# A change to a kernel

A Trainium2 kernel in raw Bass. Each change is traced through the code before it is run; then its result is given, and at the end why.

## The inputs

From the reference program:

~~~python
kernel_name = 'mk_macaron_d1_jaxref_r8_d4f7f5'
_drawn_inputs = setup_inputs
def setup_inputs(seed: int=0):
    np.random.seed(seed)
    _w = jnp.asarray
    def _L0_attn_setup():
        import jax, jax.numpy as jnp
        import numpy as np
        import math
        N_HEADS = 16
        def _rope_cache(seq_len, head_dim, dtype):
            half = head_dim // 2
            inv_freq = 1.0 / 10000.0 ** (jnp.arange(half, dtype=jnp.float32) / half)
            t = jnp.arange(seq_len, dtype=jnp.float32)
            freqs = jnp.einsum('t,f->tf', t, inv_freq)
            cos = jnp.repeat(jnp.cos(freqs), 2, axis=-1).astype(dtype)
            sin = jnp.repeat(jnp.sin(freqs), 2, axis=-1).astype(dtype)
            return (cos, sin)
        def _rotate_half(x):
            x1 = x[..., ::2]
            x2 = x[..., 1::2]
            return jnp.stack((-x2, x1), axis=-1).reshape(x.shape)
        key = jax.random.key(seed)
        ks = jax.random.split(key, 5)
        B, T, D = (2, 256, 256)
        s = 1.0 / math.sqrt(D)
        return {'x': jax.random.normal(ks[0], (B, T, D), dtype=jnp.float32), 'Wq': jax.random.normal(ks[1], (D, D), dtype=jnp.float32) * s, 'Wk': jax.random.normal(ks[2], (D, D), dtype=jnp.float32) * s, 'Wv': jax.random.normal(ks[3], (D, D), dtype=jnp.float32) * s, 'Wo': jax.random.normal(ks[4], (D, D), dtype=jnp.float32) * s}
    _L0_attn_in = _L0_attn_setup()
    def _L0_ffn_setup():
        import jax, jax.numpy as jnp
        import numpy as np
        HIDDEN = 256
        INTER = 704
        B, S = (2, 256)
        def _ternary(key, shape):
            return jax.random.randint(key, shape, -1, 2).astype(jnp.float32)
        key = jax.random.key(seed)
        ks = jax.random.split(key, 7)
        x = jax.random.normal(ks[0], (B, S, HIDDEN), dtype=jnp.float32)
        gate_w = _ternary(ks[1], (INTER, HIDDEN))
        up_w = _ternary(ks[2], (INTER, HIDDEN))
        down_w = _ternary(ks[3], (HIDDEN, INTER))
        gate_s = jax.random.uniform(ks[4], (INTER,), minval=0.01, maxval=0.1, dtype=jnp.float32)
        up_s = jax.random.uniform(ks[5], (INTER,), minval=0.01, maxval=0.1, dtype=jnp.float32)
        down_s = jax.random.uniform(ks[6], (HIDDEN,), minval=0.01, maxval=0.1, dtype=jnp.float32)
        return {'x': x, 'gate_w': gate_w, 'up_w': up_w, 'down_w': down_w, 'gate_s': gate_s, 'up_s': up_s, 'down_s': down_s}
    _L0_ffn_in = _L0_ffn_setup()
    _d = {'L0_attn_x': _L0_attn_in['x'], 'L0_attn_Wq': _L0_attn_in['Wq'], 'L0_attn_Wk': _L0_attn_in['Wk'], 'L0_attn_Wv': _L0_attn_in['Wv'], 'L0_attn_Wo': _L0_attn_in['Wo'], 'L0_ffn_gate_w': _L0_ffn_in['gate_w'], 'L0_ffn_up_w': _L0_ffn_in['up_w'], 'L0_ffn_down_w': _L0_ffn_in['down_w'], 'L0_ffn_gate_s': _L0_ffn_in['gate_s'], 'L0_ffn_up_s': _L0_ffn_in['up_s'], 'L0_ffn_down_s': _L0_ffn_in['down_s']}
    _x0 = _d['L0_attn_x']
    _d['L0_attn_x'] = jax.random.normal(jax.random.fold_in(jax.random.key(seed), 1), (4, 1024, 256), dtype=_x0.dtype)
    del _x0
    return _d
def setup_inputs(seed=0):
    import zlib
    import numpy as np
    out = dict(_drawn_inputs(seed))
    spreads = {}
    factors = {}
    for name, (base, spread) in spreads.items():
        noise = np.random.default_rng([zlib.crc32(name.encode()), seed]).standard_normal(out[name].shape)
        drawn = base * np.exp(spread * noise) if base else spread * noise
        out[name] = jnp.asarray(drawn.astype(out[name].dtype))
    for name, factor in factors.items():
        out[name] = (out[name] * factor).astype(out[name].dtype)
    return out
~~~

## The kernel

This version passes the check below. Parts that the changes do not touch are left out, as marked.

~~~python
from contextlib import ExitStack
import numpy as np
import concourse.bass as bass
from concourse import mybir
from concourse.alu_op_type import AluOpType as ALU
F32 = mybir.dt.float32
F32R = mybir.dt.float32r
BF16 = mybir.dt.bfloat16
ACT = mybir.ActivationFunctionType
AX = mybir.AxisListType.X
P = 128
B, T, D = 4, 1024, 256
H, HD = 16, 16
INTER = 704
NT = B * T // P
BT = T // P
NI = 6
GUW = 2 * INTER
NG = 4
LAG = 1
# ... lines 21 to 31 left out
    def wait(self, *toks):
        for tok in toks:
            if tok is None:
                continue
            sem, val = tok
            if self.seen.get(sem, 0) < val:
                self.seen[sem] = val
                self.ops.append((None, sem, val))
    def do(self, fn, sem=None, by=1, general=False):
        self.ops.append((fn, sem, by) if not general else (fn, sem, by, True))
        if sem is not None:
            sem.n += by
            return (sem, sem.n)
        return None
    def mark(self):
        return len(self.ops)
# ... lines 48 to 58 left out
class Ring:
    def __init__(self, bufs):
        self.bufs = bufs
        self.free = [[] for _ in bufs]
        self.at = -1
    def take(self):
        self.at = (self.at + 1) % len(self.bufs)
        return self.at, self.bufs[self.at], self.free[self.at]
def macaron(nc, x_in, wgu, wd, wqkv, wo, gsc, usc, dsc, ident_in, cos_in, sin_in, strip_in, out):
    ctx = ExitStack()
    with ctx:
        mem_base = 16512
        cursor = [mem_base]
        def place(name, shape, dt=F32, at=None):
            size = int(np.prod(shape[1:])) * (2 if dt == BF16 else 4)
            off = cursor[0] if at is None else at
            t = nc.alloc_sbuf_tensor_at(name, list(shape), dt, offset=off)
            if at is None:
                cursor[0] = (off + size + 31) // 32 * 32
                assert cursor[0] <= 229344, (name, cursor[0])
            return t
        sems = {}
        def sem(name):
            if name not in sems:
                sems[name] = Sem(ctx.enter_context(nc.semaphore(name)))
            return sems[name]
        PE, DVE, ACTE, POOL, SP = Queue(), Queue(), Queue(), Queue(), Queue()
        tn, ve, sc, gp = nc.tensor, nc.vector, nc.scalar, nc.gpsimd
        psum = ctx.enter_context(nc.psum_tensor("psum", [P, 8, 512], F32))
        X = place("X", [P, NT, D])
        IDT = place("IDT", [P, P])
# ... lines 90 to 92 left out
        DS = place("DS", [P, D])
        GS = place("GS", [P, NI])
        US = place("US", [P, NI])
# ... lines 96 to 98 left out
        FS = place("FS", [1, 1])
        FLAG = place("FLAG", [1, 2], mybir.dt.int32)
        WQH = place("WQH", [P, 2, 768], F32R)
# ... lines 102 to 108 stand in the diff
            toks = [(s, s.n) for s in sems.values() if s.n]
            for q in (PE, DVE, ACTE, POOL, SP):
                q.wait(*toks)
        def load(name, dst, src):
            return SP.do(lambda: nc.sync.dma_start(dst, src), sem(name), 16)
# ... lines 114 to 117 left out
        def banks(*ids):
            r = Ring([psum[:, i, :] for i in ids])
            r.free = [psfree[i] for i in ids]
            return r
        def release(free, *toks):
            free[:] = [t for t in toks if t is not None]
        def layernorm_stats(tiles, ST, MV, VE, RS, free, tag):
            n = len(tiles)
            DVE.wait(*free)
            for i, t in enumerate(tiles):
                DVE.wait(xtok[t])
                a = DVE.do(lambda i=i, t=t: ve.bn_stats(ST[:, i, :], X[:, t, :]), sem("dve_bn" + tag))
            DVE.wait(a)
            for i in range(n):
                a = DVE.do(lambda i=i: ve.bn_aggr(MV[:, i, :], ST[:, i, :]), sem("dve_bn" + tag))
            DVE.wait(a)
            v = DVE.do(lambda: ve.tensor_scalar(VE[:, 0:n], MV[:, 0:n, 1], EPS, None, ALU.add), sem("dve_var" + tag))
            POOL.wait(v, nh_tok)
            return POOL.do(lambda: gp.tensor_tensor(RS[:, 0:n], VE[:, 0:n], NH[:, 0:n], ALU.pow), sem("pool_rstd" + tag))
        def normalise(i, t, XN, MV, RS, rstd, tag):
            DVE.wait(rstd)
            return DVE.do(lambda: ve.tensor_scalar(XN[:, i, :], X[:, t, :], MV[:, i, 0:1], RS[:, i:i + 1],
# ... lines 140 to 151 stand in the diff
            d = DVE.do(lambda: ve.tensor_scalar(FL[:, 2:4], FL[:, 0:2], 0.0, None, ALU.not_equal), sem("dve_flag"))
            PE.wait(d, nh_tok)
            bank, free = psum[:, 6, :], psfree[6]
            PE.wait(*free)
            t = PE.do(lambda: tn.matmul(bank[0:1, 0:2], ONE[:, 0:1], FL[:, 2:4], start=True, stop=True), sem("pe_flag"))
            DVE.wait(t)
            d = DVE.do(lambda: ve.tensor_reduce(out=FS[0:1, 0:1], in_=bank[0:1, 0:2], axis=AX, op=ALU.add), sem("dve_flag"))
            release(free, d)
            DVE.wait(d)
# ... lines 161 to 228 stand in the diff
            hl_tok, hh_tok = {}, {}
            st_free = []
            xn_tok = {}
            rstd = {}
            def ln_stats(c):
# ... lines 234 to 246 stand in the diff
                        PE.wait(xn_tok[c, i])
                        tok = PE.do(lambda kt=kt, i=i, bank=bank: tn.transpose(
# ... lines 249 to 267 stand in the diff
                return tok
            def gate_up(c, i):
                _, gb, gfree = gu.take()
                gt = up_matmuls(c, 2 * P * i, gb, gfree)
                if i < 5:
                    _, ub, ufree = gu.take()
                    ut = up_matmuls(c, 2 * P * i + P, ub, ufree)
                    gp_, up_ = slice(0, P), slice(0, P)
                else:
                    ub, ut = gb, gt
# ... lines 278 to 297 stand in the diff
                if i == 5:
                    gu_tok[c] = ut
            def down(c, pr):
                _, bank, free = dn.take()
                PE.wait(*free)
                for tt in range(2):
# ... lines 304 to 311 stand in the diff
                                start=(n == 0), stop=(n == 17)), sem("pe_dn" + tag) if last else None,
                                general=w is WDL)
# ... lines 314 to 320 stand in the diff
                release(free, d)
                t = 4 * c + 2 * pr
                POOL.wait(d, xn_tok[c, 3])
                a = POOL.do(lambda: gp.tensor_tensor(X[:, t:t + 2, :], X[:, t:t + 2, :], t2[:, :, :], ALU.add),
                            sem("pool_x" + tag))
                release(tfree, a)
                xtok[t] = xtok[t + 1] = a
# ... lines 328 to 410 stand in the diff
            np_free, nm_free = {0: [], 1: []}, {0: [], 1: []}
            nm_dma = {}
            def qkv_steps(b, pr):
                t0 = BT * b + 2 * pr
                tiles = [t0, t0 + 1]
                s = {}
                def stats():
                    s["rstd"] = layernorm_stats(tiles, ST, MV, VE, RS, st_free, "_a")
# ... lines 419 to 428 stand in the diff
                    PE.wait(*free)
                    tok = product(bank, i, 0, 512, k, hi, lo, WQH, WQL, wq_tok)
                    t = 2 * pr + i
                    DVE.wait(tok, tab, *t1_free)
# ... lines 433 to 439 stand in the diff
                    for g in range(NG):
                        POOL.wait(*r_read.get(NG * b + g - 6, []))
                    POOL.wait(d)
# ... lines 443 to 449 stand in the diff
                                dst[:, :, :, e0], v1[:, :, :, e0], v2[:, :, :, e1], ALU.add), sem("pool_r"))
                    release(t1_free, r)
                    r_tok[b, pr] = r
                def val():
                    k, hi, lo, lfree = s["lh"]
                    _, bank, free = misc.take()
                    PE.wait(*free)
# ... lines 457 to 463 stand in the diff
                    release(free, v_tok[b])
                return [stats, norm, turn, lambda: qk(0), lambda: qk(1), val]
            def lhs_parts(src, ready, done):
                _, bank, free = misc.take()
                k, _, lfree = lh.take()
                PE.wait(ready, *free)
# ... lines 470 to 477 left out
                ACTE.wait(tok, *lfree)
                hi = ACTE.do(lambda: sc.activation(LH[k][:, :, :, :], b4, ACT.Copy), sem("act_lh"))
# ... lines 480 to 484 left out
            def product(dst, i, col, n, k, hi, lo, wh, wl, wtok):
                m = 0
                PE.wait(*wtok)
                for kt in range(2):
                    for x, w, need in ((LH, wh, hi), (LL, wh, lo), (LH, wl, hi)):
                        PE.wait(need)
# ... lines 491 to 495 left out
            def stack_steps(gr, half):
                b, g = divmod(gr, NG)
                s = {}
                GH, GL, g_read = GH2[half], GL2[half], g_free[half]
                def turn():
                    _, bank, free = misc.take()
                    PE.wait(r_tok[b, 2 * half], r_tok[b, 2 * half + 1], *free)
                    for i in range(4):
                        src = R[gr % 6][:, 4 * half + i, :, :].rearrange("p a n -> p (a n)")
                        tok = PE.do(lambda i=i, src=src: tn.transpose(bank[:, i * P:(i + 1) * P], src, IDT[:, :]),
                                    sem("pe_zT") if i == 3 else None)
                    r_read.setdefault(gr, []).append(tok)
                    ACTE.wait(tok, *g_read)
                    hi = ACTE.do(lambda: sc.activation(GH[:, :], bank, ACT.Copy), sem("act_gh"))
                    DVE.wait(hi, *g_read)
                    lo = DVE.do(lambda: ve.tensor_tensor(GL[:, :], bank, f32(GH[:, :]), ALU.subtract), sem("dve_gl"))
                    release(free, lo)
                    s["parts"] = hi, lo
                def move():
# ... lines 515 to 517 left out
                    for slot, (qs, ks) in enumerate(((GH, GH), (GH, GL), (GL, GH))):
                        for p in range(2):
                            o = 32 * slot
                            todo.append((q[o:o + 32, p, n], qs[32 * p:32 * p + 32, :]))
                            for hh in range(2):
                                i, o = 64 + 32 * p + 16 * hh, 32 * slot + 16 * hh
                                todo.append((k[o:o + 16, p, hh, n], ks[i:i + 16, :]))
# ... lines 525 to 531 stand in the diff
                    release(g_read, *toks)
                    qk_tok[gr, half] = toks
                return [turn, move]
            g_free = [[], []]
            def max_steps(gr):
                q, k = Q[gr % 2], K[gr % 2]
                np_, nm = NP[gr % 2], NM[gr % 2]
                def score(t, ch, h):
                    c2 = t // 4
                    p, hh = divmod(h, 2)
                    n = 512 if ch < c2 else (t % 4 + 1) * P
                    nn = max(n, 256)
                    _, bank, free = sm.take()
                    PE.wait(*qk_tok[gr, ch], *qk_tok[gr, c2], *free)
# ... lines 546 to 553 left out
                    else:
                        DVE.wait(tab)
# ... lines 556 to 605 left out
            def units(gr):
                return [(gr, c2, j) for c2 in range(2) for j in range(4 * c2 + 4)]
            def expo_steps(u):
# ... lines 609 to 616 left out
                def head(h):
                    p, hh = divmod(h, 2)
                    _, bank, free = st.take()
                    PE.wait(nm_dma[gr, c2], *qk_tok[gr, c2], *qk_tok[gr, j // 4], *free)
                    tok = PE.do(lambda: tn.matmul(
                        bank[:, base:512], kk[0:100, p, hh, j * P:(j + 1) * P],
                        q[0:100, p, 512 * c2 + base:512 * c2 + 512], start=True, stop=True), sem("pe_st"))
                    ACTE.wait(tok, *pt_free[k])
# ... lines 625 to 627 left out
                    if h == 3:
# ... lines 629 to 632 left out
                        if d >= 0:
                            POOL.wait(e)
# ... lines 635 to 640 left out
            def weigh(done):
                (gr, c2, j), k, skip, n, e = done
                b, g = divmod(gr, NG)
                if j == 0:
                    _, bank, free = ob.take()
# ... lines 646 to 652 stand in the diff
                    v = V[b % 2][:, j, col:col + 32]
                    tok = PE.do(lambda h=h, v=v: tn.matmul(
# ... lines 655 to 658 left out
                if last:
                    ACTE.wait(tok, *os_free)
                    o_tok[gr, c2] = ACTE.do(lambda: sc.activation(OS[:, :], bank, ACT.Copy), sem("act_o"))
                    release(free, o_tok[gr, c2])
            os_free, rc_free = [], []
            o_tok = {}
            def divide(gr, c2):
                b, g = divmod(gr, NG)
                _, bank, free = misc.take()
                PE.wait(o_tok[gr, c2], *free)
# ... lines 669 to 674 left out
                r = DVE.do(lambda: ve.reciprocal(RC[:, :], v[:, :, 16]), sem("dve_rc"))
                DVE.wait(r, *on_free[b % 2])
# ... lines 677 to 688 left out
                def turn():
                    dst = []
                    s["lh"] = lhs_parts(lambda i, kt: ON[b % 2][:, t + i, kt * P:(kt + 1) * P], on_tok[b], dst)
                    release(on_free[b % 2], *dst)
# ... lines 693 to 709 left out
            def spread(steps, a, z):
                return [(a + (z - a) * (i + 0.5) / len(steps), f) for i, f in enumerate(steps)]
            def spread_by(steps, a, z):
                whole, at, plan = sum(n for n, _ in steps), 0, []
                for n, f in steps:
                    plan.append((a + (z - a) * (at + n / 2) / whole, f))
                    at += n
                return plan
            late = {}
            def timetable(gr):
                b, g = divmod(gr, NG)
                plan = [(0.55, lambda: divide(gr, 0))]
# ... lines 722 to 729 left out
                if gr + 2 < 4 * NG:
                    turn, move = stack_steps(gr + 2, 0)
                    turn1, move1 = stack_steps(gr + 2, 1)
                    plan += [(0.62, turn), (0.73, move), (0.93, turn1)]
# ... lines 734 to 790 stand in the diff
        def _(eng):
            SP.play(eng)
        @block.gpsimd
        def _(eng):
            POOL.play(eng)
        @block.scalar
        def _(eng):
            ACTE.play(eng)
        @block.vector
        def _(eng):
            DVE.play(eng)
        @block.tensor
        def _(eng):
# ... lines 804 to 813 left out
def rope_tables():
    half = HD // 2
# ... lines 816 to 827 left out
    gt, ut = a["ffn_gate_w"].T, a["ffn_up_w"].T
# ... lines 829 to 833 left out
    wd = np.zeros((NI * P, D), np.float32)
# ... lines 835 to 837 left out
    us = np.zeros((P, NI), np.float32)
# ... lines 839 to 867 left out
~~~

## The check

Each version is built for the chip and then run in the instruction-level simulator with its race detector on. The run must end, and the outputs must be finite and agree with the reference within bounds. A version can fail by a data race, a semaphore race, a deadlock, NaN or inf, wrong values, a read of memory that it has not written, or a refusal by the build. The simulator fills memory that was never written with NaN and refuses most reads of bytes that still belong to an earlier tile. The race detector takes semaphore waits and drains, with what follows from them, as order. Queue order serves between TensorE's matmuls and transposes, except in the row-tile case below; on another engine it does not order a compute instruction's write after an earlier compute instruction's read, whatever the distance. It also counts as data races, when nothing orders them, two engines on one PSUM bank and 32-partition quadrant, reads included; two matmuls from different row tiles of one tiling mode into one bank and quadrant; and two Pool instructions in which different Q7 cores both read or both write the same 16 partitions, the cores being counted from each operand's start partition. A wait on an engine's compute instruction covers its earlier compute instructions. Most reads of SBUF or PSUM bytes last written under another tensor's name are refused, padding included.

## Change 1, to the kernel above

~~~diff
--- before.py
+++ after.py
@@ -102,7 +102,48 @@
         WQL = place("WQL", [P, 2, 768], F32R)
         WOH = place("WOH", [P, 2, D], F32R)
         WOL = place("WOL", [P, 2, D], F32R)
-        region = cursor[0]
+        raw1 = cursor[0]
+        R = [place(f"R{i}", [P, BT, 2, 64]) for i in range(4)]
+        V = [place("V0", [P, BT, 288])]
+        XNA = place("XNa", [P, 2, D])
+        LH = [place("LH", [P, 2, 2, P], F32R)]
+        LL = [place("LL", [P, 2, 2, P], F32R)]
+        rot = cursor[0]
+        T1 = place("T1", [P, 32, HD])
+        T2A = place("T2a", [P, 32, HD])
+        rest1 = cursor[0]
+        R += [place(f"R{i}", [P, BT, 2, 64]) for i in range(4, 6)]
+        qk0 = cursor[0]
+        Q = [place("Q0", [P, 2, T], F32R)]
+        K = [place("K0", [P, 2, 2, T], F32R)]
+        q1 = cursor[0]
+        Q += [place("Q1", [P, 2, T], F32R)]
+        vk1 = cursor[0]
+        V += [place("V1", [P, BT, 288])]
+        K += [place("K1", [P, 2, 2, T], F32R)]
+        gsplit = cursor[0]
+        GH2 = [place(f"GH{i}", [P, 512], F32R) for i in range(2)]
+        GL2 = [place(f"GL{i}", [P, 512], F32R) for i in range(2)]
+        pt0 = cursor[0]
+        ONR = place("ONR", [2, 2 * T], F32R, at=pt0)
+        PT = [place(f"PT{i}", [P, 4, 512]) for i in range(3)]
+        on0 = cursor[0]
+        ON = [place(f"ON{i}", [P, BT, D]) for i in range(2)]
+        os0 = cursor[0]
+        OS = place("OS", [P, 512])
+        NMT = Ring([place("NMT", [8, 512], F32R)])
+        NP_AT = cursor[0]
+        NP = [place(f"NP{i}", [P, 2, 8, 4]) for i in range(2)]
+        NM = [place(f"NM{i}", [P, 2, 4, 4, 2], F32R) for i in range(2)]
+        RC = place("RC", [P, 16])
+        ST = place("STa", [P, 2, 6])
+        MV = place("MVa", [P, 2, 2])
+        VE = place("VEa", [P, 2])
+        RS = place("RSa", [P, 2])
+        STF = place("STf", [P, 4, 6])
+        MVF = place("MVf", [P, 4, 2])
+        VEF = place("VEf", [P, 4])
+        RSF = place("RSf", [P, 4])
         def f32(ap):
             return ap.bitcast(F32)
         def barrier():
@@ -140,12 +181,12 @@
                                                    ALU.subtract, ALU.mult), sem("dve_xn" + tag))
         POOL.do(lambda: gp.memset(ONE[:, :], 1.0), sem("pool_const"))
         nh_tok = POOL.do(lambda: gp.memset(NH[:, :], -0.5), sem("pool_const"))
-        marks, flag_tok = [], []
+        marks, flag_tok, raw_read, over = [], [], [], {}
         def weights_flag(WGL, WDL, wgl_tok, wdl_tok):
-            DVE.wait(wgl_tok)
+            DVE.wait(*wgl_tok)
             DVE.do(lambda: ve.tensor_reduce(out=FL[:, 0:1], in_=f32(WGL[:, :, :]), axis=mybir.AxisListType.XY, op=ALU.max,
                                             apply_absolute_value=True), sem("dve_flag"))
-            DVE.wait(wdl_tok)
+            DVE.wait(*wdl_tok)
             d = DVE.do(lambda: ve.tensor_reduce(out=FL[:, 1:2], in_=f32(WDL[:, :, :]), axis=mybir.AxisListType.XY,
                                                 op=ALU.max, apply_absolute_value=True), sem("dve_flag"))
             DVE.wait(d)
@@ -161,68 +202,101 @@
             d = DVE.do(lambda: ve.tensor_copy(FLAG[0:1, 0:1], FS[0:1, 0:1]), sem("dve_flag"))
             flag_tok.append(d)
         def ffn(ph):
-            cursor[0] = region
             tag = f"_f{ph}"
-            WGH = place("WGH" + tag, [P, 2, GUW], F32R)
-            WGL = place("WGL" + tag, [P, 2, GUW], F32R)
-            WDH = place("WDH" + tag, [P, NI, D], F32R)
-            WDL = place("WDL" + tag, [P, NI, D], F32R)
-            XN = place("XNf" + tag, [P, 4, D])
-            XH = [place(f"XHf{i}" + tag, [P, 2, 512], F32R) for i in range(2)]
-            XL = [place(f"XLf{i}" + tag, [P, 2, 512], F32R) for i in range(2)]
-            G = Ring([place(f"G{i}" + tag, [P, 512]) for i in range(2)])
-            HF = Ring([place(f"HF{i}" + tag, [P, 512]) for i in range(2)])
-            HH = [place(f"HH{i}" + tag, [P, NI, 512], F32R) for i in range(2)]
-            HL = [place(f"HL{i}" + tag, [P, NI, 512], F32R) for i in range(2)]
-            T2 = Ring([place(f"T2{i}" + tag, [P, 2, D]) for i in range(2)])
-            ST = place("STf" + tag, [P, 4, 6])
-            MV = place("MVf" + tag, [P, 4, 2])
-            VE = place("VEf" + tag, [P, 4])
-            RS = place("RSf" + tag, [P, 4])
-            RG = place("RG" + tag, [P, 2, GUW])
-            RD = place("RD" + tag, [P, NI, D])
-            if ph == 1:
-                RQ = place("RQ" + tag, [P, 2, 768])
-                RO = place("RO" + tag, [P, 2, D])
-            xt = banks(0, 1)
-            gu = banks(2, 3, 4, 5)
-            dn = banks(6, 7)
-            if ph == 1:
+            here = [None]
+            def lay(name, shape, dt=F32, at=None):
+                if at is not None:
+                    here[0] = at
+                size = int(np.prod(shape[1:])) * 4
+                t = place(name + tag, shape, dt, at=here[0])
+                here[0] += size
+                return t
+            first = ph == 1
+            RG = lay("RG", [P, 2, GUW], at=raw1)
+            if first:
+                RD = lay("RD", [P, NI, D])
+                RQ = lay("RQ", [P, 2, 768])
+                RO = lay("RO", [P, 2, D])
+                assert here[0] <= rot
+                WGH = lay("WGH", [P, 2, GUW], F32R, at=rest1)
+                WGL = lay("WGL", [P, 2, GUW], F32R)
+                WDH = lay("WDH", [P, NI, D], F32R)
+            else:
+                WGH = lay("WGH", [P, 2, GUW], F32R)
+                RD = lay("RD", [P, NI, D], at=rest1)
+                WGL = lay("WGL", [P, 2, GUW], F32R, at=qk0)
+                WDH = lay("WDH", [P, NI, D], F32R)
+            WDL = lay("WDL", [P, NI, D], F32R)
+            XN = lay("XN", [P, 4, D], at=None if first else rot)
+            XH, XL, HH, HL = [], [], [], []
+            for i in range(2):
+                XH.append(lay(f"XH{i}", [P, 2, 512], F32R, at=None if first else (on0, gsplit)[i]))
+                XL.append(lay(f"XL{i}", [P, 2, 512], F32R))
+            G = [lay(f"G{i}", [P, 512], at=None if first or i else q1) for i in range(2)]
+            HF = [lay(f"HF{i}", [P, 512]) for i in range(2)]
+            for i in range(2):
+                HH.append(lay(f"HH{i}", [P, NI, 512], F32R, at=None if first else (pt0, vk1)[i]))
+                HL.append(lay(f"HL{i}", [P, NI, 512], F32R))
+            T2 = [lay(f"T2{i}", [P, 2, D], at=None if first or i else os0) for i in range(2)]
+            if first:
+                assert here[0] <= NP_AT
+            G, HF, T2 = Ring(G), Ring(HF), Ring(T2)
+            ST, MV, VE, RS = STF, MVF, VEF, RSF
+            xt = banks(5, 6)
+            gu = banks(1, 2, 3, 4)
+            dn = banks(0, 7)
+            need = (lambda name: []) if first else (lambda name: over[name]())
+            wg_cols = [(0, 384), (384, 768), (768, 1152), (1152, GUW)]
+            wd_rows = [(0, 3), (3, NI)]
+            tk = {"id": None, "sc": None, "ds": None}
+            rg_tok, rd_tok, wgh_tok, wgl_tok, wdh_tok, wdl_tok = {}, {}, {}, {}, {}, {}
+            def load_gate_up():
+                src = wgu.rearrange("(k p) n -> p k n", p=P)
+                SP.wait(*need("RG"))
+                for i, (a, z) in enumerate(wg_cols):
+                    rg_tok[i] = load(f"dma_rg{i}" + tag, RG[:, :, a:z], src[:, :, a:z])
+            def load_down():
+                src = wd.rearrange("(k p) n -> p k n", p=P)
+                SP.wait(*need("RD"))
+                for i, (a, z) in enumerate(wd_rows):
+                    rd_tok[i] = load(f"dma_rd{i}" + tag, RD[:, a:z, :], src[:, a:z, :])
+            def loads():
                 def load_x(c):
                     tok = load(f"dma_x{c}", X[:, 4 * c:4 * c + 4, :], xsrc[:, 4 * c:4 * c + 4, :])
                     for t in range(4 * c, 4 * c + 4):
                         xtok[t] = tok
                 load_x(0)
-                id_tok = load("dma_id", IDT[:, :], ident_in)
-            else:
-                id_tok = None
-            rg_tok = load("dma_rg", RG[:, :, :], wgu.rearrange("(k p) n -> p k n", p=P))
-            if ph == 1:
+                tk["id"] = ACTE.do(lambda: nc.scalar.dma_start(IDT[:, :], ident_in), sem("dma_id"), 16)
+                load_gate_up()
                 load("dma_sc", GS[:, :], gsc)
-                sc_tok = load("dma_sc", US[:, :], usc)
+                tk["sc"] = load("dma_sc", US[:, :], usc)
                 load_x(1)
-            else:
-                sc_tok = None
-            rd_tok = load("dma_rd", RD[:, :, :], wd.rearrange("(k p) n -> p k n", p=P))
-            if ph == 1:
-                ds_tok = load("dma_ds", DS[:, :], dsc.unsqueeze(0).broadcast_to([P, D]))
+                load_down()
+                tk["ds"] = load("dma_ds", DS[:, :], dsc.unsqueeze(0).broadcast_to([P, D]))
                 for c in range(2, 8):
                     load_x(c)
-                rq_tok = load("dma_rq", RQ[:, :, :], wqkv.rearrange("(k p) n -> p k n", p=P))
-                ro_tok = load("dma_ro", RO[:, :, :], wo.rearrange("(k p) n -> p k n", p=P))
+                tk["rq"] = load("dma_rq", RQ[:, :, :], wqkv.rearrange("(k p) n -> p k n", p=P))
+                tk["ro"] = load("dma_ro", RO[:, :, :], wo.rearrange("(k p) n -> p k n", p=P))
                 load("dma_tab", COS[:, :, :], cos_in)
                 load("dma_tab", SIN[:, :, :], sin_in)
                 load("dma_tab", STRIP[:, :], strip_in)
-            else:
-                ds_tok = None
             def split(dst_h, dst_l, raw, tok, name):
-                DVE.wait(tok)
+                DVE.wait(tok, *need("QK0"))
                 h = DVE.do(lambda: ve.tensor_copy(dst_h, raw), sem("dve_wh" + name))
-                POOL.wait(h)
+                POOL.wait(h, *need("QK0"))
                 return h, POOL.do(lambda: gp.tensor_tensor(dst_l, raw, f32(dst_h), ALU.subtract), sem("pool_wl" + name))
-            for i in range(2):
-                DVE.do(lambda i=i: ve.memset(f32(HH[i][0:64, 5, :]), 0.0), sem("dve_hz" + tag))
-                hz = DVE.do(lambda i=i: ve.memset(f32(HL[i][0:64, 5, :]), 0.0), sem("dve_hz" + tag))
+            def split_gate_up(i):
+                c = slice(*wg_cols[i])
+                wgh_tok[i], wgl_tok[i] = split(WGH[:, :, c], WGL[:, :, c], RG[:, :, c], rg_tok[i], tag)
+            def split_down(i):
+                c = slice(*wd_rows[i])
+                wdh_tok[i], wdl_tok[i] = split(WDH[:, c, :], WDL[:, c, :], RD[:, c, :], rd_tok[i], tag)
+            hz = {}
+            def clear():
+                for i in range(2):
+                    DVE.wait(*need(f"HH{i}"))
+                    DVE.do(lambda i=i: ve.memset(f32(HH[i][0:64, 5, :]), 0.0), sem("dve_hz" + tag))
+                    hz[i] = DVE.do(lambda i=i: ve.memset(f32(HL[i][0:64, 5, :]), 0.0), sem("dve_hz" + tag))
             pe_xT = {}
             xh_tok, xl_tok = {}, {}
             gu_tok, dn_tok = {}, {}
@@ -234,13 +308,13 @@
                 rstd[c] = layernorm_stats(range(4 * c, 4 * c + 4), ST, MV, VE, RS, st_free, tag)
             def ln_norm(c, i):
                 if i == 0:
-                    DVE.wait(pe_xT.get((c - 1, 1)))
+                    DVE.wait(pe_xT.get((c - 1, 1)), *need("XN"))
                 xn_tok[c, i] = normalise(i, 4 * c + i, XN, MV, RS, rstd[c], tag)
                 if i == 3:
                     release(st_free, xn_tok[c, i])
-            def transposes(c):
-                PE.wait(id_tok)
-                for kt in range(2):
+            def transposes(c, kts=(0, 1)):
+                PE.wait(tk["id"])
+                for kt in kts:
                     _, bank, free = xt.take()
                     PE.wait(*free)
                     for i in range(4):
@@ -249,19 +323,20 @@
                             bank[:, i * P:(i + 1) * P], XN[:, i, kt * P:(kt + 1) * P], IDT[:, :]),
                             sem("pe_xT" + tag) if i == 3 else None)
                     pe_xT[c, kt] = tok
-                    ACTE.wait(tok, gu_tok.get(c - 2))
+                    ACTE.wait(tok, gu_tok.get(c - 2), *need(f"XH{c % 2}"))
                     xh_tok[c, kt] = ACTE.do(lambda kt=kt, bank=bank: sc.activation(
                         XH[c % 2][:, kt, :], bank, ACT.Copy), sem("act_xh" + tag))
-                    DVE.wait(xh_tok[c, kt], gu_tok.get(c - 2))
+                    DVE.wait(xh_tok[c, kt], gu_tok.get(c - 2), *need(f"XH{c % 2}"))
                     xl_tok[c, kt] = DVE.do(lambda kt=kt, bank=bank: ve.tensor_tensor(
                         XL[c % 2][:, kt, :], bank, f32(XH[c % 2][:, kt, :]), ALU.subtract), sem("dve_xl" + tag))
                     release(free, xl_tok[c, kt])
             def up_matmuls(c, col, bank, free):
-                PE.wait(wgh_tok, wgl_tok, *free)
+                part = next(i for i, (a, z) in enumerate(wg_cols) if a <= col < z)
+                PE.wait(wgh_tok[part], wgl_tok[part], *free)
                 parts = [(WGH, XH, 0, xh_tok), (WGL, XH, 0, xh_tok), (WGH, XL, 0, xl_tok),
                          (WGH, XH, 1, xh_tok), (WGL, XH, 1, xh_tok), (WGH, XL, 1, xl_tok)]
-                for n, (w, x, kt, need) in enumerate(parts):
-                    PE.wait(need[c, kt])
+                for n, (w, x, kt, ready) in enumerate(parts):
+                    PE.wait(ready[c, kt])
                     tok = PE.do(lambda kt=kt, w=w, x=x, n=n: tn.matmul(
                         bank, w[:, kt, col:col + P], x[c % 2][:, kt, :], start=(n == 0), stop=(n == 5)),
                         sem("pe_gu" + tag) if n == 5 else None, general=w is WGL)
@@ -278,20 +353,20 @@
                     gp_, up_ = slice(0, 64), slice(64, P)
                 _, g, gf = G.take()
                 _, hf, hfree = HF.take()
-                ACTE.wait(gt, sc_tok, *gf)
+                ACTE.wait(gt, tk["sc"], *gf, *need("G"))
                 a = ACTE.do(lambda: sc.activation(g[up_, :], gb[gp_, :], ACT.Silu, scale=GS[gp_, i:i + 1]),
                             sem("act_silu" + tag))
                 if i < 5:
                     release(gfree, a)
-                DVE.wait(a, ut, sc_tok, *hfree)
+                DVE.wait(a, ut, tk["sc"], *hfree, *need("G"))
                 h = DVE.do(lambda: ve.scalar_tensor_tensor(hf[up_, :], ub[up_, :], US[up_, i:i + 1], g[up_, :],
                                                            ALU.mult, ALU.mult), sem("dve_h" + tag))
                 release(ufree if i < 5 else gfree, h)
                 release(gf, h)
-                DVE.wait(h, hz, dn_tok.get((c - 2, 1)))
+                DVE.wait(h, hz[c % 2], dn_tok.get((c - 2, 1)), *need(f"HH{c % 2}"))
                 hh_tok[c, i] = DVE.do(lambda: ve.tensor_copy(HH[c % 2][up_, i, :], hf[up_, :]), sem("dve_hh" + tag))
                 q, en, name = (POOL, gp, "pool_hl") if i < 5 else (DVE, ve, "dve_hl")
-                q.wait(hh_tok[c, i], dn_tok.get((c - 2, 1)))
+                q.wait(hh_tok[c, i], hz[c % 2], dn_tok.get((c - 2, 1)), *need(f"HH{c % 2}"))
                 hl_tok[c, i] = q.do(lambda: en.tensor_tensor(
                     HL[c % 2][up_, i, :], hf[up_, :], f32(HH[c % 2][up_, i, :]), ALU.subtract), sem(name + tag))
                 release(hfree, hl_tok[c, i])
@@ -304,8 +379,8 @@
                     n = 0
                     s = slice((2 * pr + tt) * P, (2 * pr + tt + 1) * P)
                     for i in range(NI):
-                        for h, w, need in ((HH, WDH, hh_tok), (HH, WDL, hh_tok), (HL, WDH, hl_tok)):
-                            PE.wait(need[c, i], wdl_tok, wdh_tok)
+                        for h, w, ready in ((HH, WDH, hh_tok), (HH, WDL, hh_tok), (HL, WDH, hl_tok)):
+                            PE.wait(ready[c, i], wdl_tok[i // 3], wdh_tok[i // 3])
                             last = n == 17 and tt == 1
                             tok = PE.do(lambda tt=tt, i=i, h=h, w=w, n=n, s=s: tn.matmul(
                                 bank[:, tt * D:(tt + 1) * D], h[c % 2][:, i, s], w[:, i, :],
@@ -314,7 +389,7 @@
                             n += 1
                 dn_tok[c, pr] = tok
                 _, t2, tfree = T2.take()
-                DVE.wait(tok, ds_tok, *tfree)
+                DVE.wait(tok, tk["ds"], *tfree, *need("T2"))
                 d = DVE.do(lambda: ve.scalar_tensor_tensor(
                     t2[:, :, :], bank.rearrange("p (a b) -> p a b", a=2), 0.5,
                     DS[:, :].unsqueeze(1).broadcast_to([P, 2, D]), ALU.mult, ALU.mult), sem("dve_t2" + tag))
@@ -328,83 +403,71 @@
                 if ph == 2:
                     SP.wait(a)
                     SP.do(lambda: nc.sync.dma_start(xdst[:, t:t + 2, :], X[:, t:t + 2, :]), sem("dma_out"), 16)
-            ln_stats(0)
-            for i in range(4):
-                ln_norm(0, i)
-            transposes(0)
-            wgh_tok, wgl_tok = split(WGH[:, :, :], WGL[:, :, :], RG[:, :, :], rg_tok, tag)
-            wdh_tok, wdl_tok = split(WDH[:, :, :], WDL[:, :, :], RD[:, :, :], rd_tok, tag)
-            if ph == 1:
-                weights_flag(WGL, WDL, wgl_tok, wdl_tok)
-            else:
+            def start():
+                return [lambda: ln_stats(0), lambda: ln_norm(0, 0), lambda: ln_norm(0, 1), lambda: ln_norm(0, 2),
+                        lambda: ln_norm(0, 3), lambda: transposes(0, (0,)), lambda: transposes(0, (1,))]
+            def prepare():
+                return ([lambda i=i: split_gate_up(i) for i in range(4)] + [lambda i=i: split_down(i) for i in range(2)])
+            def main(side, begin):
+                side = list(side)
+                clear()
+                if not first:
+                    marks.append(PE.mark())
+                for c in range(8):
+                    if first and c == 1:
+                        weights_flag(WGL, WDL, list(wgl_tok.values()), list(wdl_tok.values()))
+                        PE.wait(flag_tok[0])
+                        marks.append(PE.mark())
+                    for i in range(NI):
+                        gate_up(c, i)
+                        if c >= begin and side:
+                            side.pop(0)()
+                        if c < 7 and i == 0:
+                            ln_stats(c + 1)
+                        if i in (1, 2):
+                            if c < 7:
+                                ln_norm(c + 1, 2 * i - 2)
+                                ln_norm(c + 1, 2 * i - 1)
+                            if c:
+                                down(c - 1, i - 1)
+                        if c < 7 and i in (2, 3):
+                            transposes(c + 1, (i - 2,))
+                    if first and c == 1:
+                        wq = split(WQH[:, :, :], WQL[:, :, :], RQ[:, :, :], tk["rq"], "_q")
+                        wo_ = split(WOH[:, :, :], WOL[:, :, :], RO[:, :, :], tk["ro"], "_o")
+                        raw_read.extend([*wgl_tok.values(), *wdl_tok.values(), wq[1], wo_[1]])
+                assert not side
+                down(7, 0)
+                down(7, 1)
                 marks.append(PE.mark())
-            for c in range(8):
-                if ph == 1 and c == 1:
-                    PE.wait(flag_tok[0])
-                    marks.append(PE.mark())
-                gate_up(c, 0)
-                gate_up(c, 1)
-                if c:
-                    down(c - 1, 0)
-                    down(c - 1, 1)
-                if c < 7:
-                    ln_stats(c + 1)
-                for i in range(2, 6):
-                    gate_up(c, i)
-                    if c < 7:
-                        ln_norm(c + 1, i - 2)
-                if c < 7:
-                    transposes(c + 1)
-                if ph == 1 and c == 1:
-                    split(WQH[:, :, :], WQL[:, :, :], RQ[:, :, :], rq_tok, "_q")
-                    split(WOH[:, :, :], WOL[:, :, :], RO[:, :, :], ro_tok, "_o")
-            down(7, 0)
-            down(7, 1)
-            marks.append(PE.mark())
+            return loads, load_gate_up, load_down, prepare, start, main
         def attention():
-            cursor[0] = region
-            R = [place(f"R{i}", [P, BT, 2, 64]) for i in range(6)]
-            V = [place(f"V{i}", [P, BT, 288]) for i in range(2)]
-            Q = [place(f"Q{i}", [P, 2, T], F32R) for i in range(2)]
-            K = [place(f"K{i}", [P, 2, 2, T], F32R) for i in range(2)]
-            GH2 = [place(f"GH{i}", [P, 512], F32R) for i in range(2)]
-            GL2 = [place(f"GL{i}", [P, 512], F32R) for i in range(2)]
-            PT = [place(f"PT{i}", [P, 4, 512]) for i in range(3)]
-            ONR = place("ONR", [2, 2 * T], F32R, at=cursor[0] - 8192)
-            ON = [place(f"ON{i}", [P, BT, D]) for i in range(2)]
-            XN = place("XNa", [P, 2, D])
-            LH = [place("LH", [P, 2, 2, P], F32R)]
-            LL = [place("LL", [P, 2, 2, P], F32R)]
-            T1 = place("T1", [P, 32, HD])
-            T2 = place("T2a", [P, 32, HD])
-            OS = place("OS", [P, 512])
-            NP = [place(f"NP{i}", [P, 2, 8, 4]) for i in range(2)]
-            NM = [place(f"NM{i}", [P, 2, 4, 4, 2], F32R) for i in range(2)]
-            NMT = Ring([place("NMT", [8, 512], F32R)])
-            RC = place("RC", [P, 16])
-            ST = place("STa", [P, 2, 6])
-            MV = place("MVa", [P, 2, 2])
-            VE = place("VEa", [P, 2])
-            RS = place("RSa", [P, 2])
             st = banks(0, 1)
             sm = banks(2, 3, 4)
             misc = banks(5, 6)
             ob = banks(7)
             lh = Ring([0])
-            for i in range(2):
-                vone = POOL.do(lambda i=i: gp.memset(V[i][:, :, :], 1.0), sem("pool_ones"))
-            POOL.do(lambda: gp.memset(f32(ONR[:, :]), 1.0), sem("pool_ones"))
-            for i in range(2):
-                kz = POOL.do(lambda i=i: gp.memset(f32(K[i][:, :, :, :]), 0.0), sem("pool_ones"))
-            SP.wait(kz)
-            for i in range(2):
+            vone, one = {}, {}
+            def values_ones(i):
+                POOL.wait(*raw_read)
+                vone[i] = POOL.do(lambda: gp.memset(V[i][:, :, :], 1.0), sem("pool_ones"))
+            def keys_ones(i, zero):
+                SP.wait(zero)
                 for hh in range(2):
                     o = 96 + 2 * hh
-                    one = SP.do(lambda i=i, hh=hh, o=o: nc.sync.dma_start(
-                        f32(K[i][o:o + 2, :, hh, :]), f32(ONR[:, :]).rearrange("r (p n) -> r p n", p=2)), sem("dma_one"), 16)
-            tab = (sem("dma_tab"), sem("dma_tab").n)
+                    one[i] = SP.do(lambda i=i, hh=hh, o=o: nc.sync.dma_start(
+                        f32(K[i][o:o + 2, :, hh, :]), f32(ONR[:, :]).rearrange("r (p n) -> r p n", p=2)),
+                        sem("dma_one"), 16)
+            def constants():
+                ones = POOL.do(lambda: gp.memset(f32(ONR[:, :]), 1.0), sem("pool_ones"))
+                zero = DVE.do(lambda: ve.memset(f32(K[0][:, :, :, :]), 0.0), sem("dve_kz"))
+                SP.wait(ones)
+                keys_ones(0, zero)
+                keys_ones(1, POOL.do(lambda: gp.memset(f32(K[1][:, :, :, :]), 0.0), sem("pool_ones")))
+                values_ones(1)
+            tab = (sem("dma_tab"), 48)
             r_tok, v_tok = {}, {}
-            r_read, v_read = {}, {}
+            r_read, v_read = {g: raw_read for g in range(-6, 0)}, {-2: raw_read}
             xn_free, st_free, t1_free = [], [], []
             qk_tok, qk_free = {}, {(i, j): [] for i in range(2) for j in range(2)}
             on_tok, on_free = {}, {0: [], 1: []}
@@ -419,10 +482,10 @@
                 def norm():
                     DVE.wait(*xn_free)
                     for i, t in enumerate(tiles):
-                        s["xn"] = normalise(i, t, XN, MV, RS, s["rstd"], "_a")
+                        s["xn"] = normalise(i, t, XNA, MV, RS, s["rstd"], "_a")
                     release(st_free, s["xn"])
                 def turn():
-                    s["lh"] = lhs_parts(lambda i, kt: XN[:, i, kt * P:(kt + 1) * P], s["xn"], xn_free)
+                    s["lh"] = lhs_parts(lambda i, kt: XNA[:, i, kt * P:(kt + 1) * P], s["xn"], xn_free)
                 def qk(i):
                     k, hi, lo, lfree = s["lh"]
                     _, bank, free = misc.take()
@@ -433,7 +496,7 @@
                     ps = bank.rearrange("p (h d) -> p h d", d=HD)
                     DVE.do(lambda: ve.tensor_tensor(T1[:, :, :], ps, COS[:, t, :].unsqueeze(1).broadcast_to([P, 32, HD]),
                                                     ALU.mult), sem("dve_rope"))
-                    d = DVE.do(lambda: ve.tensor_tensor(T2[:, :, :], ps,
+                    d = DVE.do(lambda: ve.tensor_tensor(T2A[:, :, :], ps,
                                                         SIN[:, t, :].unsqueeze(1).broadcast_to([P, 32, HD]),
                                                         ALU.mult), sem("dve_rope"))
                     release(free, d)
@@ -443,7 +506,7 @@
                     for g in range(NG):
                         dst = R[(NG * b + g) % 6][:, t, :, :].rearrange("p a (h d) -> p a h d", d=HD)
                         v1 = T1[:, :, :].rearrange("p (a h) d -> p a h d", a=2)[:, :, 4 * g:4 * g + 4, :]
-                        v2 = T2[:, :, :].rearrange("p (a h) d -> p a h d", a=2)[:, :, 4 * g:4 * g + 4, :]
+                        v2 = T2A[:, :, :].rearrange("p (a h) d -> p a h d", a=2)[:, :, 4 * g:4 * g + 4, :]
                         for e in range(2):
                             e0, e1 = slice(8 * e, 8 * e + 8), slice(8 - 8 * e, 16 - 8 * e)
                             r = POOL.do(lambda dst=dst, v1=v1, v2=v2, e0=e0, e1=e1: gp.tensor_tensor(
@@ -457,7 +520,7 @@
                     for i in range(2):
                         tok = product(bank[:, i * D:(i + 1) * D], i, 512, 256, k, hi, lo, WQH, WQL, wq_tok)
                     release(lfree, tok)
-                    ACTE.wait(tok, vone, *v_read.get(b - 2, []))
+                    ACTE.wait(tok, vone[b % 2], *v_read.get(b - 2, []))
                     v_tok[b] = ACTE.do(lambda: sc.activation(
                         V[b % 2][:, 2 * pr:2 * pr + 2, 0:272].rearrange("p a (h n) -> p a h n", n=17)[:, :, :, 0:16],
                         bank.rearrange("p (a h n) -> p a h n", a=2, n=16), ACT.Copy), sem("act_v"))
@@ -525,7 +588,7 @@
                     toks = []
                     for queue, eng, part, ds in ((SP, nc.sync, todo[:CUT], sem(f"dma_qk{half}")),
                                                  (POOL, nc.gpsimd, todo[CUT:], sem(f"dma_qkp{half}"))):
-                        queue.wait(*s["parts"], one, *qk_free[gr % 2, half])
+                        queue.wait(*s["parts"], one[gr % 2], *qk_free[gr % 2, half])
                         for dst, src in part:
                             tok = queue.do(lambda eng=eng, dst=dst, src=src: eng.dma_start(f32(dst), f32(src)), ds, 16)
                         toks.append(tok)
@@ -646,7 +709,7 @@
                     PE.wait(*free)
                     obank[0] = (bank, free)
                 bank, free = obank[0]
-                PE.wait(e, v_tok[b], vone)
+                PE.wait(e, v_tok[b], vone[b % 2])
                 last = j == 4 * c2 + 3
                 for h in range(4):
                     col = 17 * (4 * g + h)
@@ -734,57 +797,83 @@
                     late[gr + 1] += [(0.06, move1)]
                 side = []
                 if b + 1 < B:
-                    for pr in {0: (0,), 1: (1, 2), 2: (3,), 3: ()}[g]:
+                    for pr in ((0,), (1, 2), (3,), ())[g]:
                         side += qkv_steps(b + 1, pr)
                 if b:
-                    for pr in {0: (0,), 1: (), 2: (1,), 3: (2, 3)}[g]:
+                    for pr in ((0,), (), (1,), (2, 3))[g] if b + 1 < B else ((0,), (1,), (2, 3), ())[g]:
                         side += oproj_steps(b - 1, pr)
                 plan += spread(side, 0.15, 0.95)
+                if gr == 4 * NG - 2:
+                    plan += [(0.97, load_gate_up2), (0.98, load_down2)]
+                if gr == 4 * NG - 1:
+                    plan += spread(prepare2(), 0.1, 0.6) + spread(start2(), 0.6, 0.95)
                 return sorted(plan, key=lambda x: x[0])
-            for pr in range(4):
-                for f in qkv_steps(0, pr):
+            over.update(
+                RG=lambda: [t for g in range(12, 16) for t in r_read[g]] + v_read[2],
+                RD=lambda: r_read[10] + r_read[11],
+                QK0=lambda: qk_free[0, 0] + qk_free[0, 1],
+                XN=lambda: t1_free,
+                XH0=lambda: on_free[0],
+                XH1=lambda: g_free[0] + g_free[1],
+                G=lambda: qk_free[1, 0] + qk_free[1, 1],
+                HH0=lambda: pt_free[0] + pt_free[1] + pt_free[2],
+                HH1=lambda: v_read[3] + qk_free[1, 0] + qk_free[1, 1],
+                T2=lambda: os_free + NMT.free[0])
+            def early():
+                return [lambda: values_ones(0)] + qkv_steps(0, 0) + qkv_steps(0, 1)
+            def run():
+                constants()
+                for f in stack_steps(0, 0) + qkv_steps(0, 2) + qkv_steps(0, 3):
                     f()
-            for half in range(2):
-                for f in stack_steps(0, half):
-                    f()
-            for tiles, shift, rows in max_steps(0):
+                (tiles, shift, rows), (tiles1, shift1, rows1) = max_steps(0)
                 for _, f in tiles:
                     f()
                 shift()
+                for f in stack_steps(0, 1):
+                    f()
                 rows()
-            for f in stack_steps(1, 0):
-                f()
-            turn, move = stack_steps(1, 1)
-            turn()
-            late[0] = [(0.06, move)]
+                for f in stack_steps(1, 0):
+                    f()
+                turn, move = stack_steps(1, 1)
+                turn()
+                late[0] = spread_by(tiles1, 0.0, 0.25) + [(0.255, shift1), (0.27, rows1), (0.06, move)]
+                groups()
+            def tail():
+                out = [lambda: divide(4 * NG - 1, 1)]
+                for pr in range(4):
+                    out += oproj_steps(B - 1, pr)
+                return out
             pend = []
-            for gr in range(4 * NG):
-                plan = timetable(gr)
-                us = units(gr)
-                room = [512 - max(j - 4 * c2, 0) * P for _, c2, j in us]
-                room = [n + 150 for n in room]
-                at = 0
-                for n, u in enumerate(us):
-                    for h, step in enumerate(expo_steps(u)):
-                        step()
-                        now = (sum(room[:n]) + room[n] * (h + 1) / 4) / sum(room)
-                        while at < len(plan) and plan[at][0] < now:
-                            plan[at][1]()
-                            at += 1
-                        if h == 0 and len(pend) > LAG:
-                            weigh(pend.pop(0))
-                assert at == len(plan)
-            while pend:
-                weigh(pend.pop(0))
-            divide(4 * NG - 1, 1)
-            for pr in range(4):
-                for f in oproj_steps(B - 1, pr):
-                    f()
-        ffn(1)
+            def groups():
+                for gr in range(4 * NG):
+                    plan = timetable(gr)
+                    us = units(gr)
+                    room = [512 - max(j - 4 * c2, 0) * P for _, c2, j in us]
+                    room = [n + 150 for n in room]
+                    at = 0
+                    for n, u in enumerate(us):
+                        for h, step in enumerate(expo_steps(u)):
+                            step()
+                            now = (sum(room[:n]) + room[n] * (h + 1) / 4) / sum(room)
+                            while at < len(plan) and plan[at][0] < now:
+                                plan[at][1]()
+                                at += 1
+                            if h == 0 and len(pend) > LAG:
+                                weigh(pend.pop(0))
+                    assert at == len(plan)
+                while pend:
+                    weigh(pend.pop(0))
+            return early, run, tail
+        loads1, _, _, prepare1, start1, main1 = ffn(1)
+        loads2, load_gate_up2, load_down2, prepare2, start2, main2 = ffn(2)
+        early, run, tail = attention()
+        loads1()
+        for f in start1() + prepare1():
+            f()
+        main1(early(), 3)
         barrier()
-        attention()
-        barrier()
-        ffn(2)
+        run()
+        main2(tail(), 0)
         SP.wait((sem("dma_out"), sem("dma_out").n))
         block = ctx.enter_context(nc.Block())
         @block.sync
~~~

### Trace

1. The diff, hunk by hunk.
- Placement: all attention buffers are now placed once from `raw1`. `ONR` moves from the last 8192 bytes of `PT` to `pt0`. `STF..RSF` are new.
- `weights_flag`: takes lists of tokens.
- `ffn`: overlays by `lay(..., at=)`, banks renumbered (xt 5,6; gu 1-4; dn 0,7), loads and splits in chunks, and `need(...)` guards from `over`.
- `transposes`, `up_matmuls`, `gate_up`, `down`: per-chunk tokens and `need` waits.
- `main`: runs a `side` list between FFN steps.
- `attention`: `vone` and `one` become per buffer, `constants()` is new, `tab` is fixed at 48, and `r_read`/`v_read` are seeded with `raw_read`.
- `qkv_steps`, `stack_steps`, `weigh`: `XNA`, `T2A`, `one[gr % 2]`, `vone[b % 2]`.
- Schedule: FFN 2's loads, splits and start run in groups 14 and 15; `early`, `run`, `tail` replace the second barrier.

2. Space. Offsets from `raw1`: R0-3 0-16384, V0 to 25600, XNA 27648, LH 29696, LL 31744 (`rot`), T1/T2A 35840 (`rest1`), R4-5 44032 (`qk0`), Q0 52224, K0 68608 (`q1`), Q1 76800 (`vk1`), V1 86016, K1 102400 (`gsplit`), GH/GL 110592 (`pt0`), PT 135168 (`on0`), ON 151552 (`os0`), OS and NMT 155648 (`NP_AT`). The old attention held the same buffers. Growth is STF 96 + MVF 32 + VEF 32 + RSF 32 = 192 bytes. The base includes left-out lines, so the total cannot be formed; the growth is small.

3. FFN 1 against early attention. RG 0-11264, RD 17408, RQ 23552, RO 25600 overlap R0-3 and V0. Does `qkv_steps(0, 0)` write R0 while RG is still read? POOL waits `r_read.get(NG * b + g - 6)`, keys -6 to -3, which hold `raw_read`. That list is filled at the end of c = 1, and `early()` starts at c = 3. Its POOL tokens follow the DVE copies through `POOL.wait(h, ...)`. `values_ones(0)` waits on it too. WGH at 35840 covers R4-5, but b = 0 uses only R0-3. Closed.

4. FFN 2 against attention.
- RG and WGH span 0-22528, over R0-3 and V0. `RG` waits r_read of groups 12-15 and v_read[2]; `turn1` of group 15 is emitted in group 13, before `load_gate_up2` at 0.97 of group 14.
- RD lies on R4-5, last used by groups 10 and 11.
- WGL, WDH, WDL end at 67584, inside Q0/K0, guarded by `QK0`.
- XN equals T1/T2A.
- XH0/XL0 are ON0's 8192 bytes; b = 2's projections end in group 14.
- XH1/XL1 equal GH/GL. G/HF equal Q1.
- HH0/HL0 equal PT's 24576. HH1/HL1 end at 101376, inside V1/K1.
- T2 equals OS and NMT; the tail's `divide` is popped at c = 0, before the first `down` at c = 1.
Each has its guard in `over`, though the lines setting `qk_free` and `os_free` are left out.

5. PSUM. `banks` uses the same `psfree[i]` lists everywhere, so xt and misc on banks 5 and 6 hand them over by emission order. `weights_flag` waits for and releases `psfree[6]`. The early steps use only misc. Closed.

6. `tab = (sem("dma_tab"), 48)`: three loads of 16, all counted. The sum is the full count, so no partial wait exists.

7. Group 0's second half is now scored late. `move` of (1, 1) at 0.06 increments `dma_qk1`, while PE first waits for `qk_tok[0, 1]` in `tiles1`. Could group 1's increments meet that wait? Turn (1, 1) runs `ACTE.wait(tok, *g_read)`, and `release(g_read, *toks)` put group 0's full counts there. Move (1, 1) waits `s["parts"]`, hence follows the complete group 0 count. Group 1's increments come only after that value was reached. Closed.
`rows1` at 0.27 precedes unit (0, 1, 0): the first four units end at 1880/6408 = 0.293. `nm_dma[0, 1]` should then be set in time.

8. `dma_one`. The removed code kept one final token, 64, and every `move` waited for 64: all four DMAs. Now `constants()` emits on SP:
- wait `ones`, wait `zero`, two DMAs into K0: 16, 32, so `one[0]` = (dma_one, 32);
- wait for the K1 memset, two DMAs into K1: 48, 64, so `one[1]` = (dma_one, 64).
`stack_steps(0, 0)` then runs `queue.wait(*s["parts"], one[gr % 2], ...)` with gr = 0: SP and POOL wait for `dma_one` >= 32.
Does anything hold K1's DMAs until K0's have landed? SP's only wait between them is on POOL's memset of K1. POOL did the ONR memset, then the K1 memset; neither waits on `dma_one`. So all four DMAs may be in flight.

9. What may 32 mean then? The Trainium skill's DMA page says that a DMA's increments arrive per engine, that completion is not FIFO per issuing engine, and that two in-flight DMAs sharing one semaphore can satisfy a wait before the earlier one has landed. Here 16 from the first K0 DMA and 16 from a K1 DMA, or any such mix, give 32. SP itself reaches the wait after issuing all four. Unlike step 7, no chain makes increments 33-64 follow the first 32. This wait can be met by different increments on any data. The chunked FFN loads avoid this with separate names, `dma_rg{i}` and `dma_rd{i}`; `dma_one` has no such split.

10. A second consequence: `ONR` now shares bytes with PT0. K1's DMAs read ONR. The first group's exponentials write PT with ACT after score matmuls that follow `qk_tok[0, 0]`, which implies only `one[0]`. `one[1]` is first waited for by group 1's move, on SP and POOL, which ACT's group 0 path is not shown to depend on. So PT0's first write may also be unordered with K1's DMA reads. It comes later than the waits of step 8.

11. Remaining places. The marks still come to four: two in each `main`. General matmuls (WGL, WDL) carry no increment, since n = 5 and n = 17 use WGH and HL. `hz[c % 2]` is set by `clear()` before the first `gate_up`. Tail steps start at one per `gate_up` from c = 0; the chunk 6 statistics are emitted at c = 5, after 31 `gate_up` calls, with the length of `oproj_steps` left out. Nothing further is found.

12. Weighing. The overlays, banks and `dma_qk` counts hold on the printed lines. The split of `one` into 32 and 64 on one semaphore does not: the wait for 32 stands after four unordered DMAs. It is met first, in the first `move` after the barrier, and on every schedule the order is missing. The ONR/PT0 overlap follows later as a data race. The forecast is a semaphore race on `dma_one`.

Verdict before the run: it fails with a semaphore race (chance of passing: 8 in 100).

### Result

The version failed with a semaphore race.

~~~text
SemaphoreRace: SP (I-245) waits for semaphore $159 dma_one >= 32, which can be met by SP (I-237) (incremented it to 16), SP (I-238) (incremented it to 32) and also by SP (I-240) (incremented it to 48), SP (I-241) (incremented it to 64): on hardware the wait may pass after either.
~~~

## Trying a fix

Steps 8 and 9 found this: SP (I-245) accepts `dma_one` >= 32, countable from I-240 and I-241 for K1 instead of I-237 and I-238 for K0. Each key buffer needs its own semaphore. Step 10's overlap is mended too: ACT's first PT0 write must wait for `one[1]`.

~~~diff
--- before.py
+++ after.py
@@ -458,5 +458,5 @@
                     one[i] = SP.do(lambda i=i, hh=hh, o=o: nc.sync.dma_start(
                         f32(K[i][o:o + 2, :, hh, :]), f32(ONR[:, :]).rearrange("r (p n) -> r p n", p=2)),
-                        sem("dma_one"), 16)
+                        sem(f"dma_one{i}"), 16)
             def constants():
                 ones = POOL.do(lambda: gp.memset(f32(ONR[:, :]), 1.0), sem("pool_ones"))
@@ -685,5 +685,5 @@
                         bank[:, base:512], kk[0:100, p, hh, j * P:(j + 1) * P],
                         q[0:100, p, 512 * c2 + base:512 * c2 + 512], start=True, stop=True), sem("pe_st"))
-                    ACTE.wait(tok, *pt_free[k])
+                    ACTE.wait(tok, one[1], *pt_free[k])
                     e = ACTE.do(lambda: sc.activation(PT[k][:, h, 0:n], bank[:, skip:512], ACT.Exp, scale=0.25),
                                 sem("act_exp"))
~~~

Each `one[i]` becomes 32 on a semaphore that only its two DMAs raise, so it means both have landed. ACT then writes PT0 only after K1's DMAs have read ONR; those DMAs wait only for Pool memsets, so no cycle arises. One semaphore is added and no space. The remaining risk is a second fault in the rescheduled group 0 or the FFN 2 overlays, some of whose guards rest on left-out lines. Chance of passing: 77 in 100.

The patched version passed the check.

The run confirms that the reported race is gone and nothing else is caught; the patched version was not run on a chip. Separate counts cure it. The `one[1]` wait keeps ACT's first exponential behind K1's copies; "must wait" is stronger than shown: within one ring a later write comes after an earlier read, SP issues group 0's first `move` copies after K1's copies, and PE waits for `qk_tok[0, 0]`, so where the two share rings an order may already stand. "Those DMAs wait only for Pool memsets" is false: SP first waits for `zero`, DVE's memset; still no cycle.

## Why change 1 failed

A wait for a partial total of DMAs in flight on one semaphore holds only if increments outside it are ordered after the wait or after those it counts. The Trainium skill's DMA page supplies the ground: DMAs in flight on one semaphore can fill each other's counts. Before the change every move waited for 64, the full total. By that page a chip is exposed too: group 0's first `move` could start before K0's ones have landed. Not run on a chip.

The trace in hindsight. Steps 8 and 9 decided it: they counted 16, 32, 48, 64 and found no wait that holds the K1 copies back until K0's have landed. The message confirms the wait value and all four increments.

Step 12 did overreach elsewhere: it turned step 10's "may" into "follows later as a data race", which no run shows. Step 10's "implies only `one[0]`" also passed over the order of reads and later writes within SP's rings. The failing run reported only the semaphore, and the patched version orders the first write of PT0 after K1's copies, so its pass leaves open whether the overlap raced without that wait.

Step 4 relied on left-out lines for `qk_free` and `os_free`, and step 2 formed no total; the patched version's pass supports the guards in the simulator, and its build shows that the space suffices.

To carry over. When one token for a whole batch of DMAs on a shared semaphore is split into a token per buffer, check that every increment outside a smaller value is ordered after the wait for that value or after the increments it counts, or give each buffer its own semaphore.
